# A change to a kernel

A Trainium2 kernel in Tile for eight cores. Each change is traced through the code before it is run; then its result is given, and at the end why.

## The inputs

From the reference program:

~~~python
kernel_name = 'mk_seq_preln_d1_jaxref_r4_5cbb7b'
_drawn_inputs = setup_float32
def setup_float32(seed: int=0):
    np.random.seed(seed)
    _w = jnp.asarray
    def _L0_attn_setup():
        import jax, jax.numpy as jnp
        import numpy as np
        B, S, E = (2, 1024, 256)
        H = 16
        W = 64
        def _chunk3(x):
            prev = jnp.pad(x[:, :-1], ((0, 0), (1, 0), (0, 0), (0, 0), (0, 0)))
            nxt = jnp.pad(x[:, 1:], ((0, 0), (0, 1), (0, 0), (0, 0), (0, 0)))
            return jnp.stack([prev, x, nxt], axis=-1)
        key = jax.random.key(0)
        ks = jax.random.split(key, 4)
        hs = jax.random.normal(ks[0], (B, S, E), jnp.float32)
        def lin(k):
            kw, kb = jax.random.split(k)
            return (jax.random.normal(kw, (E, E), jnp.float32) * 0.02, jax.random.normal(kb, (E,), jnp.float32) * 0.02)
        Wq, bq = lin(ks[1])
        Wk, bk = lin(ks[2])
        Wv, bv = lin(ks[3])
        return {'hidden_states': hs, 'Wq': Wq, 'bq': bq, 'Wk': Wk, 'bk': bk, 'Wv': Wv, 'bv': bv}
    _L0_attn_in = _L0_attn_setup()
    def _L0_ffn_setup():
        import jax, jax.numpy as jnp
        import numpy as np
        D = 256
        H = 1024
        E = 8
        TOPK = 2
        CAP_F = 1.25
        key = jax.random.key(0)
        ks = jax.random.split(key, 6)
        sc = 0.02
        return {'x': jax.random.normal(ks[0], (4, 512, D), jnp.float32), 'Wg': jax.random.normal(ks[1], (D, E), jnp.float32) * sc, 'bg': jnp.zeros((E,), jnp.float32), 'W1': jax.random.normal(ks[2], (E, D, H), jnp.float32) * sc, 'W2': jax.random.normal(ks[3], (E, D, H), jnp.float32) * sc, 'W3': jax.random.normal(ks[4], (E, H, D), jnp.float32) * sc}
    _L0_ffn_in = _L0_ffn_setup()
    _d = {'L0_attn_hidden_states': _L0_attn_in['hidden_states'], 'L0_attn_Wq': _L0_attn_in['Wq'], 'L0_attn_bq': _L0_attn_in['bq'], 'L0_attn_Wk': _L0_attn_in['Wk'], 'L0_attn_bk': _L0_attn_in['bk'], 'L0_attn_Wv': _L0_attn_in['Wv'], 'L0_attn_bv': _L0_attn_in['bv'], 'L0_ffn_Wg': _L0_ffn_in['Wg'], 'L0_ffn_bg': _L0_ffn_in['bg'], 'L0_ffn_W1': _L0_ffn_in['W1'], 'L0_ffn_W2': _L0_ffn_in['W2'], 'L0_ffn_W3': _L0_ffn_in['W3']}
    _x0 = _d['L0_attn_hidden_states']
    _d['L0_attn_hidden_states'] = jax.random.normal(jax.random.fold_in(jax.random.key(0), 1), (32, 512, 256), dtype=_x0.dtype)
    del _x0
    return _d
def setup_float32(seed=0):
    import zlib
    import numpy as np
    out = dict(_drawn_inputs(seed))
    spreads = {'L0_ffn_bg': (0.0, 0.749)}
    factors = {'L0_attn_Wq': 8.0,
     'L0_attn_bq': 8.0,
     'L0_attn_Wk': 8.0,
     'L0_attn_bk': 200.0,
     'L0_attn_bv': 2.787,
     'L0_ffn_Wg': 3.457,
     'L0_ffn_W1': 3.033,
     'L0_ffn_W2': 3.0,
     'L0_ffn_W3': 2.999}
    for name, (base, spread) in spreads.items():
        noise = np.random.default_rng([zlib.crc32(name.encode()), seed]).standard_normal(out[name].shape)
        drawn = base * np.exp(spread * noise) if base else spread * noise
        out[name] = jnp.asarray(drawn.astype(out[name].dtype))
    for name, factor in factors.items():
        out[name] = (out[name] * factor).astype(out[name].dtype)
    return out
def setup_inputs():
    return {k: jnp.asarray(v).astype(jnp.bfloat16) for k, v in setup_float32(0).items()}
~~~

## The kernel

This version passes the check below. Parts that the changes do not touch are left out, as marked.

~~~python
from contextlib import ExitStack
from itertools import chain
import concourse.bass as bass
import concourse.tile as tile
from concourse import mybir
from concourse.libnrt import PhysicalAddress, logical_to_physical_core_id
from concourse.masks import make_identity
from concourse.replica_groups import get_dma_mask_from_physical
from concourse.kernels.custom_comms.mesh import (
    tile_mesh_alltoall_device,
)
BF = mybir.dt.bfloat16
F16 = mybir.dt.float16
F32 = mybir.dt.float32
I32 = mybir.dt.int32
U32 = mybir.dt.uint32
ALU = mybir.AluOpType
ACTF = mybir.ActivationFunctionType
AX = mybir.AxisListType
NSTEP = 4
NE = 8
CAP = 2560
EPS = 1e-5
T1 = 2
PHASES = ((0, 1), (1, T1))
NPASS = -(-(18 - 1 - T1) // T1)
HALF = 1024
VS = 4096
RW = 304
BIG = 65536.0
DEN_LO = 1e-20
DEN_HI = 1e30
REDO = 32
GROUPS = [list(range(8))]
def input_shard_spec():
    return {}
def bc(ap, shape):
    return ap.to_broadcast(shape)
class K:
    def __init__(self, tc, ins, outs):
        self.tc = tc
        self.nc = tc.nc
        self.ins = ins
        self.out = outs[0]
    def consts(self, pool, psum):
        nc, ins = self.nc, self.ins
        self.ident = pool.tile([128, 128], F16, name="ident")
        make_identity(nc, self.ident[:])
        self.identb = identb = pool.tile([128, 128], BF, name="identb")
        make_identity(nc, identb[:])
        ones = pool.tile([128, 128], F16, name="ones")
        nc.vector.memset(ones[:], 1.0)
        self.ones = ones
        self.c128 = pool.tile([128, 128], F16, name="c128")
        nc.vector.memset(self.c128[:], 1.0 / 128)
        def mask(name, pattern, base, cm, op):
            m = pool.tile([128, 128], F16, name=name)
            nc.gpsimd.affine_select(m[:], ones[:], pattern, op, 0.0, base=base, channel_multiplier=cm)
            return m
# ... lines 60 to 62 left out
        le16b = pool.tile([128, 128], F16, name="le16b")
# ... lines 64 to 68 left out
        self.m_eq = pool.tile([128, 128], F16, name="m_eq")
        nc.vector.tensor_copy(self.m_eq[:], tri_strict[:])
        self.m_all0 = pool.tile([128, 128], F16, name="m_all0")
        p0 = pool.tile([128, 1], F32, name="p0")
        self.p0 = p0
        pi = pool.tile([128, 1], I32, name="pi")
        nc.gpsimd.iota(pi[:], [[0, 1]], base=0, channel_multiplier=1)
        pb = pool.tile([128, 1], I32, name="pb")
# ... lines 77 to 79 left out
        self.m_pre = pool.tile([128, 128], F16, name="m_pre")
        nc.vector.tensor_scalar(self.m_pre[:], lt16[:], p0[:], None, ALU.mult)
        po = pool.tile([128, 1], I32, name="po")
        nc.vector.tensor_single_scalar(po[:], pi[:], 16, ALU.bitwise_and)
        modd = pool.tile([128, 1], F32, name="modd")
        nc.vector.tensor_single_scalar(modd[:], po[:], 0.0, ALU.not_equal)
        meven = pool.tile([128, 1], F32, name="meven")
        nc.vector.tensor_single_scalar(meven[:], po[:], 0.0, ALU.is_equal)
        self.modd, self.meven = modd, meven
        self.iota8 = pool.tile([128, 8], U32, name="iota8")
        nc.gpsimd.iota(self.iota8[:], [[1, 8]], base=0, channel_multiplier=0)
        nc.vector.tensor_single_scalar(self.base_loc[:], self.iota8[:], float(VS), ALU.mult)
        self.floor1 = pool.tile([128, 8], F32, name="floor1")
        nc.vector.tensor_single_scalar(self.floor1[:], self.base_loc[:], 128.0, ALU.add)
        i128 = pool.tile([128, 128], I32, name="i128")
        nc.gpsimd.iota(i128[:], [[1, 128]], base=0, channel_multiplier=0)
        self.iota128 = pool.tile([128, 128], F16, name="iota128")
        nc.vector.tensor_copy(self.iota128[:], i128[:])
        ih = pool.tile([128, 8, 3], I32, name="ih")
        nc.gpsimd.iota(ih[:], [[VS // 128, 8], [1, 3]], base=0, channel_multiplier=0)
        self.hlist = pool.tile([128, 24], F16, name="hlist")
        self.hlist0 = pool.tile([128, 24], F16, name="hlist0")
        nc.gpsimd.tensor_copy(self.hlist0[:], ih[:].rearrange("p a b -> p (a b)"))
        nc.gpsimd.tensor_copy(self.hlist[:], self.hlist0[:])
        ni = pool.tile([128, 16], I32, name="ni")
        nc.gpsimd.iota(ni[:], [[512, 4], [16, 4]], base=0, channel_multiplier=1)
        p48 = pool.tile([128, 1], I32, name="p48")
        nc.vector.tensor_single_scalar(p48[:], pi[:], 4, ALU.arith_shift_right)
        p48f = pool.tile([128, 1], F32, name="p48f")
        nc.vector.tensor_single_scalar(p48f[:], p48[:], 48.0, ALU.mult)
        self.nidx = pool.tile([128, 16], F32, name="nidx")
        nc.vector.tensor_scalar(self.nidx[:], ni[:], p48f[:], None, ALU.add)
        self.trash = [pool.tile([128, 1], F32, name=f"trash{ph}") for ph in range(2)]
        for ph in range(2):
            nc.vector.tensor_single_scalar(self.trash[ph][:], pi[:], float(HALF * (ph + 1)), ALU.add)
        self.mhalf = pool.tile([128, 4], F32, name="mhalf")
        nc.gpsimd.memset(self.mhalf[:], -0.5)
        cnt = pool.tile([128, 2], I32, name="cnt")
        nc.gpsimd.iota(cnt[:, 0:1], [[0, 1]], base=0, channel_multiplier=1)
        nc.gpsimd.iota(cnt[:, 1:2], [[0, 1]], base=127, channel_multiplier=-1)
        cf = pool.tile([128, 2], F32, name="cf")
        nc.vector.tensor_copy(cf[:], cnt[:])
        ge1 = pool.tile([128, 2], F32, name="ge1")
        nc.vector.tensor_single_scalar(ge1[:], cf[:], 63.5, ALU.is_lt)
        z1 = pool.tile([128, 2], F32, name="z1")
# ... lines 125 to 130 left out
        for i, nm in enumerate(["Wq", "Wk", "Wv"]):
            w = pool.tile([128, 2, 256], BF, name="wld", bufs=2)
            nc.scalar.dma_start(w[:], ins["L0_attn_" + nm][:, :].rearrange("(t p) d -> p t d", p=128))
            ps = psum.tile([128, 2, 256], BF, name="tp", tag="tp")
# ... lines 135 to 139 left out
            o = pool.tile([128, 2, 256], BF, name="wT" + nm)
# ... lines 141 to 146 left out
        bq16 = pool.tile([128, 2], BF, name="bq16")
        nc.scalar.dma_start(
            bq16[:], ins["L0_attn_bq"][:].rearrange("(t p) -> p t", p=128), allow_slow_non_contiguous=True
        )
        self.bq = pool.tile([128, 2], F32, name="bq")
        nc.vector.tensor_single_scalar(self.bq[:], bq16[:], 0.25, ALU.mult)
        bk16 = pool.tile([128, 2], BF, name="bk16")
        nc.scalar.dma_start(
            bk16[:], ins["L0_attn_bk"][:].rearrange("(t p) -> p t", p=128), allow_slow_non_contiguous=True
        )
        bk32 = pool.tile([128, 2], F32, name="bk32")
        nc.vector.tensor_single_scalar(bk32[:], bk16[:], -1.0, ALU.mult)
        hm = pool.tile([128, 8], F32, name="hm")
        nc.gpsimd.memset(hm[:], 1.0)
        hm2 = pool.tile([128, 8], F32, name="hm2")
        nc.gpsimd.affine_select(hm2[:], hm[:], [[-16, 8]], ALU.is_ge, 0.0, base=0, channel_multiplier=1)
        hm3 = pool.tile([128, 8], F32, name="hm3")
        nc.gpsimd.affine_select(hm3[:], hm2[:], [[16, 8]], ALU.is_ge, 0.0, base=15, channel_multiplier=-1)
        self.BKn = pool.tile([128, 2, 8], F16, name="BKn")
        for g in range(2):
            nc.vector.tensor_scalar(self.BKn[:, g, :], hm3[:], bk32[:, g:g + 1], None, ALU.mult)
        self.bv = pool.tile([128, 256], BF, name="bv")
        nc.scalar.dma_start(self.bv[:], ins["L0_attn_bv"][:].unsqueeze(0).to_broadcast([128, 256]))
        self.bg = pool.tile([128, 8], BF, name="bg")
        nc.scalar.dma_start(self.bg[:], ins["L0_ffn_bg"][:].unsqueeze(0).to_broadcast([128, 8]))
        self.Wg = pool.tile([128, 2, 8], BF, name="Wg")
        nc.scalar.dma_start(self.Wg[:], ins["L0_ffn_Wg"][:, :].rearrange("(k p) e -> p k e", p=128))
    def load_weights(self, pool, es):
        nc, ins = self.nc, self.ins
        for e in es:
            w1 = pool.tile([128, 2, 1024], BF, name=f"W1_{e}", bufs=1)
            nc.sync.dma_start(w1[:], ins["L0_ffn_W1"][e].rearrange("(k p) h -> p k h", p=128))
            w2 = pool.tile([128, 2, 1024], BF, name=f"W2_{e}", bufs=1)
            nc.sync.dma_start(w2[:], ins["L0_ffn_W2"][e].rearrange("(k p) h -> p k h", p=128))
            w3 = pool.tile([128, 8, 256], BF, name=f"W3_{e}", bufs=1)
            nc.sync.dma_start(w3[:], ins["L0_ffn_W3"][e].rearrange("(k p) d -> p k d", p=128))
            self.W1.append(w1)
            self.W2.append(w2)
            self.W3.append(w3)
    def rstd(self, pool, mv, tag):
        nc = self.nc
        ve = pool.tile([128, 4], F32, name="ve", tag=tag + "ve")
        nc.vector.tensor_single_scalar(ve[:], mv[:, :, 1], EPS, ALU.add)
        r = pool.tile([128, 4], F32, name="rs", tag=tag + "rs")
        nc.gpsimd.tensor_tensor(r[:], ve[:], self.mhalf[:], ALU.pow)
        nb = pool.tile([128, 4], F32, name="nb", tag=tag + "nb")
        nc.gpsimd.tensor_tensor(nb[:], mv[:, :, 0], r[:], ALU.mult)
        nc.gpsimd.tensor_scalar(nb[:], nb[:], -1.0, None, ALU.mult)
        return ve, r, nb
    def load_x(self, j):
        nc = self.nc
        x = self.ins["L0_attn_hidden_states"]
        xt = self.apool.tile([128, 4, 256], BF, name=f"xt{j}", bufs=1)
        nc.sync.dma_start(
            xt[:], x[bass.ds(self.pid + 8 * j, 1), :, :].rearrange("b (t p) d -> p (b t) d", p=128)
        )
        self.xt.append(xt)
    def norm1(self, j):
        nc, pool = self.nc, self.apool
        xt = self.xt[j]
        st = pool.tile([128, 4, 6], F32, name="st")
        mv = pool.tile([128, 4, 2], F32, name="mv")
        for h in range(2):
            for t in (2 * h, 2 * h + 1):
                nc.vector.bn_stats(st[:, t, :], xt[:, t, :])
            for t in (2 * h, 2 * h + 1):
                nc.vector.bn_aggr(mv[:, t, :], st[:, t, :])
# ... lines 214 to 217 left out
        xh = pool.tile([128, 4, 256], F16, name=f"xh{j % 3}", bufs=1)
        self.xh.append(xh)
        for t in range(4):
            nc.gpsimd.tensor_scalar(
                xh[:, t, :], xt[:, t, :], rs[:, t:t + 1], nb[:, t:t + 1], ALU.mult, ALU.add
            )
        yield
        yield
    def front(self, j, safe=False):
        nc, pool = self.nc, self.apool
        xt, xh = self.xt[j], self.xh[j]
        yield
        xT = pool.tile([128, 2, 576], F16, name="xT", bufs=1)
        tp = self.transposes(xh, self.pp, "pj")
        yield
        nc.vector.tensor_copy(xT[:, :, 0:512], tp[:])
        nc.vector.tensor_copy(xT[:, :, 512:576], xT[:, :, 0:64])
        yield
        QT = pool.tile([128, 2, 512], F16, name="QT")
        Kb = pool.tile([128, 2, 8, 2, 64], F16, name="Kb")
        pad = self.pad[j % 2]
        Vb = self.Vb[j % 2]
        self.fr.append((xt, QT, Kb, Vb, pad))
        for g in range(2):
            pss = []
            for W in (self.WqT, self.WkT):
                ps = self.pp.tile([128, 512], F32, name="pj", tag="pj")
# ... lines 245 to 250 left out
            Kr = pool.tile([128, 512], F16, name="Kr")
# ... lines 252 to 258 left out
        for w2 in range(2):
            pss = []
            for w in (2 * w2, 2 * w2 + 1):
                sh = w // 2
                ps = self.pp.tile([128, 2, 256], F32, name="pj", tag="pj")
                for ci in range(2):
                    c = 4 * (w % 2) + 2 * ci + sh
                    for k in range(2):
# ... lines 267 to 269 left out
                        )
                    nc.tensor.matmul(ps[:, ci, :], self.c128[:], self.bv[:], start=False, stop=True)
                pss.append(ps)
            yield
            for w, ps in zip((2 * w2, 2 * w2 + 1), pss):
                sh = w // 2
                for par in range(2):
                    lo = par * 64
                    c = 4 * (w % 2) + sh + par
                    src = ps[lo:lo + 64, :, :].rearrange("p c (r q d) -> p c r q d", q=2, d=16)[:, :, :, par, :]
                    copy = nc.scalar.copy
                    if c < 6:
                        copy(Vb[lo:lo + 64, c:c + 3:2, :, par * 17:par * 17 + 16], src)
                    else:
                        for ci in range(2):
                            copy(Vb[lo:lo + 64, (c + 2 * ci) % 8, :, par * 17:par * 17 + 16], src[:, ci])
            yield
        ps = self.pp.tile([128, 2, 16], F32, name="pj", tag="pj")
        for mi, m in ((0, 0), (1, 3)):
            for g in range(2):
                nc.tensor.matmul(
                    ps[:, mi, g * 8:(g + 1) * 8], QT[:, g, m * 128:(m + 1) * 128], self.BKn[:, g, :],
                    start=True, stop=True,
                )
        yield
# ... lines 295 to 299 left out
    def scores(self, j, g, k):
        nc = self.nc
        xt, QT, Kb, Vb, pad = self.fr[j]
        P = self.P[g]
        lo = 128 if k == 0 else 64
        hi = 384 if k == 3 else 448
        tiles = [self.psS.tile([128, 2, 512], F32, name=f"S{h}", tag=f"S{h}") for h in range(2)]
        for h in range(2):
            for ci in range(2):
# ... lines 309 to 314 left out
                for r in (2 * h, 2 * h + 1):
                    nc.tensor.matmul(
                        tiles[h][:, r % 2, base:base + (q1 - q0)],
                        Kb[r * 32:(r + 1) * 32, g, c, :, :],
                        QT[r * 32:(r + 1) * 32, g, q0:q1],
                        start=True,
                        stop=True,
                    )
            nc.scalar.activation(P[:, 2 * h:2 * h + 2, k, lo:hi], tiles[h][:, :, lo:hi], ACTF.Exp)
    def pv(self, j, g, m):
        nc, pool = self.nc, self.apool
        xt, QT, Kb, Vb, pad = self.fr[j]
        P = self.P[g]
        if g == 0 and m == 0:
            self.at.append(pool.tile([128, 4, 256], F32, name="at"))
            self.dn.append(pool.tile([128, 64], F32, name="dn"))
        po = self.po.tile([128, 136], F32, name="po", tag="po")
        for r in range(4):
            srcs = [(P[:, r, m, 128:256], 2 * m), (P[:, r, m, 256:384], 2 * m + 1)]
            if m > 0:
                srcs.append((P[:, r, m - 1, 384:512], 2 * m - 1))
            if m < 3:
                srcs.append((P[:, r, m + 1, 0:128], 2 * m + 2))
            for i, (l, c) in enumerate(srcs):
                nc.tensor.matmul(
                    po[:, r * 34:(r + 1) * 34], l, Vb[:, c, g * 4 + r, :], start=(i == 0), stop=(i == len(srcs) - 1)
                )
        self.evac = (j, g, m, po)
    def finish_pv(self):
        if self.evac is None:
            return
        nc, pool = self.nc, self.apool
        j, g, m, po = self.evac
        self.evac = None
        at, dn, pad = self.at[j], self.dn[j], self.fr[j][4]
        pov = po[:].rearrange("p (h d) -> p h d", d=17)
        rec = dn[:, (m * 2 + g) * 8:(m * 2 + g + 1) * 8]
        if m in (0, 3):
            den = pool.tile([128, 8], F32, name="den")
# ... lines 354 to 360 left out
        nc.vector.tensor_tensor(
            at[:, m, g * 128:(g + 1) * 128].rearrange("p (h d) -> p h d", d=16),
            pov[:, :, 0:16],
            rec.unsqueeze(2).to_broadcast([128, 8, 16]),
            ALU.mult,
        )
    def attention(self):
        nc, E = self.nc, mybir.EngineType
        with self.tc.manual_schedule(engines={E.PE, E.Activation, E.DVE, E.Pool}):
            self.evac = None
            for j in range(2):
                for _ in self.norm1(j):
                    pass
                if j == 0:
                    for _ in self.front(0):
                        pass
            self.load_weights(self.wts, range(NE - 1))
            nc.sync.dma_start(self.yy[0][HALF:HALF + 128, :], self.zt[:])
            for i in list(range(8)) + [16]:
                nc.sync.dma_start(self.yy[1][i * 128:(i + 1) * 128, :], self.zt[:])
            norms = chain(self.norm1(2), self.norm1(3))
            fronts, posts, i = [], [], 0
            def run(gens):
                return [p for p in gens if next(p, 0) is None]
            while i < 8 * NSTEP + 4:
                if i % 8 == 2 and i < 8 * NSTEP - 8:
                    fronts.append(self.front(i // 8 + 1))
                if i % 8 == 1 and 8 < i < 8 * NSTEP + 4:
                    posts.append(self.post(i // 8 - 1))
                self.finish_pv()
                posts, fronts = run(posts), run(fronts)
                if i < 8 * NSTEP:
                    j, r = divmod(i, 8)
                    self.scores(j, r // 4, r % 4)
                if 4 <= i < 8 * NSTEP + 4:
                    j, r = divmod(i - 4, 8)
                    self.pv(j, r // 4, r % 4)
# ... lines 398 to 403 left out
    def drain(self):
        while self.posts:
            self.posts = [p for p in self.posts if next(p, 0) is None]
    def transposes(self, src, pool, tag):
        nc = self.nc
        ps = pool.tile([128, 2, 512], F16, name="tp", tag=tag)
        for t in range(4):
            for k in range(2):
                nc.tensor.transpose(
                    ps[:, k, t * 128:(t + 1) * 128], src[:, t, k * 128:(k + 1) * 128], self.ident[:]
                )
        return ps
    def post(self, j):
        nc, pool = self.nc, self.apool
        last = j == NSTEP - 1
        xt, x1, dn = self.xt[j], self.at[j], self.dn[j]
        st = pool.tile([128, 4, 6], F32, name="st2")
        mv = pool.tile([128, 4, 2], F32, name="mv2")
        lag = 1 if last else 2
        for t in range(4 + lag):
# ... lines 424 to 427 left out
            if t < 4:
                nc.gpsimd.tensor_tensor(x1[:, t, :], x1[:, t, :], xt[:, t, :], ALU.add)
            if t < 3 + lag:
                yield
        ve, rs, nb = self.rstd(pool, mv, "b")
        snd = pool.tile([128, 4, RW], F16, name="snd")
# ... lines 434 to 442 left out
        gd = pool.tile([128, 2, 64], F32, name="gd")
        bad = pool.tile([128, 1], F32, name="bad")
        nc.vector.tensor_single_scalar(gd[:, 0, :], dn[:], 1.0 / DEN_HI, ALU.is_ge)
        nc.vector.scalar_tensor_tensor(gd[:, 1, :], dn[:], 1.0 / DEN_LO, gd[:, 0, :], ALU.is_le, ALU.mult)
        nc.vector.tensor_reduce(bad[:], gd[:, 1, :], AX.X, ALU.min)
        nc.vector.tensor_scalar(
# ... lines 449 to 456 left out
        xT = pool.tile([128, 2, 512], F16, name="x2T", bufs=1)
        tp = self.transposes(snd, self.po, "po")
        nc.vector.tensor_mul(mv[:, :, 1], ve[:], rs[:])
        nc.vector.tensor_copy(snd[:, :, 300:302], mv[:])
# ... lines 461 to 468 left out
        pg = self.po.tile([128, 4, 8], F32, name="pg", tag="po")
# ... lines 470 to 475 left out
        lg = pool.tile([128, 4, 8], F32, name="lg")
        nc.vector.tensor_tensor(lg[:], pg[:], self.bg[:].unsqueeze(1).to_broadcast([128, 4, 8]), ALU.add)
        mx = pool.tile([128, 4, 8], F32, name="mx")
        mi = pool.tile([128, 4, 8], U32, name="mi")
# ... lines 480 to 483 left out
        dv = pool.tile([128, 4], F32, name="dv")
# ... lines 485 to 492 left out
        th = pool.tile([128, 4], F32, name="th")
# ... lines 494 to 497 left out
        pc = self.po.tile([128, 5, 9], F32, name="pc", tag="po")
# ... lines 499 to 515 left out
        rcv = self.apool.tile([128, 4, RW], F16, name="rcv")
        tile_mesh_alltoall_device(
            self.tc, rcv[:], snd[:], "R (S p) t f -> S (R p) t f", replica_groups=GROUPS
        )
        if not last:
# ... lines 521 to 524 left out
        S = [128, 4, 8]
        pr = self.po.tile([128, 7, 9], F32, name="pr", tag="po")
        for t in range(4):
            for u in range(4):
                m = self.m_le if u < t else (self.m_eq if u == t else self.m_lt)
                nc.tensor.matmul(pr[:, t, 0:8], m[:], rcv[:, u, 256:264], start=(u == 0), stop=(u == 3))
        nc.tensor.matmul(pr[:, 5, :], self.m_pre[:], rcv[:, 0, 291:300], start=True, stop=True)
        for u in range(4):
            nc.tensor.matmul(pr[:, 4, 0:8], self.ones[:], rcv[:, u, 256:264], start=(u == 0), stop=(u == 3))
        nc.tensor.matmul(pr[:, 6, :], self.m_all0[:], rcv[:, 0, 291:300], start=True, stop=True)
        vals = self.vals[:, j]
        for a in range(2):
# ... lines 537 to 539 left out
        slot = pool.tile(S, F32, name="slot")
        gp = pool.tile([128, 8], F32, name="gp")
        seq = pool.tile(S, F32, name="seq")
# ... lines 543 to 549 left out
        prod = pool.tile([128, 2, 4, 8], F32, name="prod")
# ... lines 551 to 554 left out
        ia = pool.tile([128, 8], F32, name="ia")
        nc.vector.tensor_reduce(ia[:], prod[:].rearrange("p c t e -> p (c t) e"), AX.X, ALU.add)
        ii = pool.tile([128, 8], I32, name="ii")
        nc.vector.tensor_copy(ii[:], ia[:])
        hl = pool.tile([128, 2, 8], I32, name="hl")
# ... lines 560 to 570 left out
        pi = self.po.tile([128, 2, 24], F32, name="pi", tag="po")
# ... lines 572 to 577 left out
        for ph in range(0 if j < 2 else 1, 2):
            for t in range(4):
                nc.sync.dma_start(self.nview(self.xin[ph], j, t), rcv[:, t, 0:256])
        if j == 1:
            self.finish_route(0)
        ms = pool.tile([128, 4, 2], F32, name="ms")
        nc.vector.tensor_add(ms[:], rcv[:, :, 300:302], rcv[:, :, 302:304])
        res = pool.tile([128, 4, 256], BF, name="res", bufs=1)
# ... lines 586 to 589 left out
        for t in range(4):
            nc.sync.dma_start(self.nview(self.yy[j // 2], j, t), res[:, t, :])
    def invert(self, pool, pi, hf, vals):
        nc = self.nc
        eq = pool.tile([128, 8, 24], F16, name="eq")
# ... lines 595 to 598 left out
        oh = pool.tile([128, 8, 2, 24], F16, name="oh", bufs=1)
# ... lines 600 to 603 left out
        for i in range(8):
            ol = pool.tile([128, 128], F16, name="ol", bufs=8)
# ... lines 606 to 609 left out
    def nview(self, d, j, t):
        return d[j * 512:(j + 1) * 512, :].rearrange("(r t p) f -> t r p f", r=8, t=4)[t]
    def finish_route(self, ph):
        nc = self.nc
        i0, nt = PHASES[ph]
        n = NE * nt
        src = self.info[:].rearrange("p a (e i) -> p a e i", e=NE)[:, :, :, i0:i0 + nt]
        f = self.cst.tile([128, 2, NE, nt], F32, name=f"inf{ph}")
        nc.vector.tensor_copy(f[:], src)
        f2 = f[:].rearrange("p a e i -> p a (e i)")
        gidx = self.cst.tile([128, n], I32, name=f"gidx{ph}")
        didx = self.cst.tile([128, n], I32, name=f"didx{ph}")
        d = self.cst.tile([128, n], F32, name=f"d{ph}")
        z = self.cst.tile([128, n], F32, name=f"z{ph}")
        nc.vector.tensor_copy(gidx[:], f2[:, 0])
        nc.vector.tensor_single_scalar(z[:], f2[:, 1], 0.0, ALU.is_equal)
        nc.vector.tensor_scalar(d[:], f2[:, 0], -1.0, self.trash[ph][:], ALU.mult, ALU.add)
        nc.vector.tensor_mul(d[:], d[:], z[:])
        nc.vector.tensor_add(didx[:], d[:], f2[:, 0])
        self.idx[ph] = (gidx, didx, f2)
    def ffn(self, ph, e):
        nc, pool = self.nc, self.fpool
        i0, nt = PHASES[ph]
        N = nt * 128
        gidx, didx, inf = self.idx[ph]
        xr = pool.tile([128, nt, 256], F16, name="xr", tag=f"xr{ph}", bufs=3)
        for i in range(nt):
            nc.gpsimd.indirect_dma_start(
                xr[:, i, :],
                None,
                self.xin[ph][:, :],
                bass.IndirectOffsetOnAxis(ap=gidx[:, e * nt + i:e * nt + i + 1], axis=0),
            )
        ps = self.ptf.tile([128, 2, N], F16, name="ftp", tag="ftp")
        for i in range(nt):
            for k in range(2):
                nc.tensor.transpose(
                    ps[:, k, i * 128:(i + 1) * 128], xr[:, i, k * 128:(k + 1) * 128], self.ident[:]
                )
        XT = pool.tile([128, 2, N], F16, name="XT", tag=f"XT{ph}")
        nc.vector.tensor_copy(XT[:], ps[:])
        h = pool.tile([128, 8, N], BF, name="h", tag=f"h{ph}")
        U = 512 // N
        for u in range(8 // U):
            pa = self.pab.tile([128, U, N], F32, name="pa", tag="pa")
            pb = self.pab.tile([128, U, N], F32, name="pb", tag="pb")
            for p, W in ((pa, self.W1[e]), (pb, self.W2[e])):
                for v in range(U):
                    hh = u * U + v
                    for k in range(2):
                        nc.tensor.matmul(
                            p[:, v, :], W[:, k, hh * 128:(hh + 1) * 128], XT[:, k, :], start=(k == 0), stop=(k == 1)
                        )
            sl = pool.tile([128, U, N], F32, name="sl", tag="sl")
            nc.scalar.activation(sl[:], pa[:], ACTF.Silu)
            nc.vector.tensor_tensor(h[:, u * U:(u + 1) * U, :], sl[:], pb[:], ALU.mult)
        for i in range(nt):
            py = self.pyp.tile([128, 256], F32, name="py", tag="py")
            for hh in range(8):
                nc.tensor.matmul(
                    py[:], h[:, hh, i * 128:(i + 1) * 128], self.W3[e][:, hh, :], start=(hh == 0), stop=(hh == 7)
                )
            c = e * nt + i
            y = pool.tile([128, 256], BF, name="y", tag="y", bufs=4)
            nc.scalar.activation(y[:], py[:], ACTF.Copy, scale=inf[:, 1, c:c + 1])
            nc.gpsimd.indirect_dma_start(
                self.yy[ph][:, :],
                bass.IndirectOffsetOnAxis(ap=didx[:, c:c + 1], axis=0),
                y[:],
                None,
                compute_op=ALU.add,
            )
    def run(self):
        nc, tc = self.nc, self.tc
        self.pid = nc.sync.partition_id()
        with ExitStack() as outer:
            def sb(name, bufs=1, st=outer):
                return st.enter_context(tc.sbuf_pool(name=name, bufs=bufs))
            def pm(name, bufs=1, st=outer):
                return st.enter_context(tc.psum_pool(name=name, bufs=bufs))
            self.cst = cst = sb("cst")
            dram = outer.enter_context(tc.tile_pool(name="dram", bufs=1, space=bass.MemoryType.DRAM))
            self.xin = [dram.tile([HALF * (p + 1), 256], F16, name=f"xin{p}") for p in range(2)]
            self.yy = [dram.tile([HALF * (p + 1) + 128, 256], BF, name=f"yy{p}") for p in range(2)]
            self.hf = cst.tile([128, NSTEP, 2, 8], F32, name="hf")
            self.vals = cst.tile([128, NSTEP, 2, 4, 2], F16, name="vals")
            self.info = cst.tile([128, 2, 24], F32, name="info")
            self.idx = [None, None]
            self.base_loc = cst.tile([128, 8], F32, name="base_loc")
            self.base_glb = cst.tile([128, 9], F32, name="base_glb")
            nc.vector.memset(self.base_glb[:], 0.0)
            with tc.psum_pool(name="pt0", bufs=1) as pt0:
                self.consts(cst, pt0)
            self.zt = cst.tile([128, 256], BF, name="zt")
            nc.gpsimd.memset(self.zt[:], 0.0)
            with ExitStack() as mid:
                self.wts = sb("wts", 1, mid)
                self.W1, self.W2, self.W3 = [], [], []
                self.apool = sb("att", 2, mid)
                self.po = pm("po", 2, mid)
                with ExitStack() as inn:
                    ap1 = sb("att1", 1, inn)
                    self.psS, self.pp = pm("psS", 1, inn), pm("pp", 2, inn)
                    self.P = [ap1.tile([128, 4, 4, 512], BF, name=f"P{g}") for g in range(2)]
                    self.Vb = [ap1.tile([128, 8, 8, 34], F16, name=f"Vb{g}") for g in range(2)]
                    self.pad = [ap1.tile([128, 2, 16], F32, name=f"pad{g}") for g in range(2)]
                    for g in range(2):
                        nc.gpsimd.memset(self.P[g][:, :, :, 0:64], 0.0)
                        nc.gpsimd.memset(self.P[g][:, :, :, 448:512], 0.0)
                        nc.gpsimd.memset(self.Vb[g][:], 0.0)
                        nc.gpsimd.memset(self.Vb[g][0:64, :, :, 16:17], 1.0)
                        nc.gpsimd.memset(self.Vb[g][64:128, :, :, 33:34], 1.0)
                    self.xt, self.xh, self.fr, self.at, self.dn = [], [], [], [], []
                    for j in range(NSTEP):
                        self.load_x(j)
                    self.attention()
                with ExitStack() as inn:
                    self.ffn_pools(sb, pm, inn)
                    self.drain()
                    for e in range(NE):
                        self.ffn(0, e)
                    self.finish_route(1)
                    code = self.overflow()
                    for e in range(NE):
                        self.ffn(1, e)
                n = nc.values_load(code[0:1, 0:1], min_val=0, max_val=NPASS + REDO)
                with tc.If(n > 0):
                    with tc.If(n < REDO):
                        self.extra(n, sb, pm)
                    with tc.If(n >= REDO):
                        self.redo(sb, pm)
            with tc.sbuf_pool(name="fin", bufs=1) as fp:
                fa = fp.tile([128, 8, 4096], BF, name="fa")
                self.gather0(fa)
                ov = self.out.rearrange("b (t r p) d -> r (b t) (p d)", r=8, p=16)
                with tc.If(self.pid == 0):
                    for r in range(8):
                        nc.sync.dma_start(ov[r], fa[:, r, :])
    def ffn_pools(self, sb, pm, st):
        self.fpool = sb("ffn", 2, st)
        self.pab, self.ptf, self.pyp = pm("pab", 2, st), pm("ptf", 1, st), pm("pyp", 1, st)
        for w in (self.W1, self.W2, self.W3):
            del w[NE - 1:]
        self.load_weights(self.fpool, [NE - 1])
    def redo(self, sb, pm):
        nc, tc = self.nc, self.tc
        nc.vector.tensor_single_scalar(self.base_loc[:], self.iota8[:], float(VS), ALU.mult)
        nc.vector.memset(self.base_glb[:], 0.0)
        nc.vector.tensor_copy(self.hlist[:], self.hlist0[:])
        for i in range(8):
            nc.sync.dma_start(self.yy[1][i * 128:(i + 1) * 128, :], self.zt[:])
        self.xh, self.fr, self.at, self.dn = [], [], [], []
        with ExitStack() as inn:
            ap1 = sb("att2", 1, inn)
            self.spool = sb("safe", 2, inn)
            self.pp, self.psr = pm("pp", 2, inn), pm("psr", 2, inn)
            self.Vb = [ap1.tile([128, 8, 8, 34], F16, name=f"Vb{g}") for g in range(2)]
            self.pad = [ap1.tile([128, 2, 16], F32, name=f"pad{g}") for g in range(2)]
            self.Ps = [ap1.tile([128, 4, 128], BF, name=f"Ps{g}") for g in range(2)]
            self.nopad = ap1.tile([128, 2], F32, name="nopad")
            nc.vector.tensor_scalar(self.nopad[:], self.haspad[:], -1.0, 3e38, ALU.add, ALU.mult)
            for g in range(2):
                nc.gpsimd.memset(self.Ps[g][:, 0, 64:128], 0.0)
                nc.gpsimd.memset(self.Ps[g][:, 3, 0:64], 0.0)
                nc.gpsimd.memset(self.Vb[g][:], 0.0)
                nc.gpsimd.memset(self.Vb[g][0:64, :, :, 16:17], 1.0)
                nc.gpsimd.memset(self.Vb[g][64:128, :, :, 33:34], 1.0)
            for j in range(NSTEP):
                for gen in (self.norm1(j), self.front(j, True)):
                    for _ in gen:
                        pass
                self.safe_attention(j)
                for _ in self.post(j):
                    pass
        with ExitStack() as inn:
            self.ffn_pools(sb, pm, inn)
            for e in range(NE):
                self.ffn(0, e)
            self.finish_route(1)
            code = self.overflow()
            for e in range(NE):
                self.ffn(1, e)
        n = nc.values_load(code[0:1, 0:1], min_val=0, max_val=NPASS + REDO)
        self.extra(n & (REDO - 1), sb, pm)
    def extra(self, n, sb, pm):
        with ExitStack() as inn:
            self.ffn_pools(sb, pm, inn)
            with self.tc.For_i(0, n):
                self.extra_pass()
    def safe_attention(self, j):
        nc, pool = self.nc, self.spool
        xt, QT, Kb, Vb, pad = self.fr[j]
        mx = pool.tile([128, 4, 16], F32, name="smx")
        for m in range(4):
            c0, c1 = max(0, 2 * m - 1), min(8, 2 * m + 3)
            for g in range(2):
                for r in range(4):
                    rows, h = slice(r * 32, (r + 1) * 32), g * 8 + 2 * r
                    ps = self.psr.tile([128, c1 - c0, 2, 64], F32, name="sr", tag="sr")
                    nc.tensor.matmul(
                        ps[:].rearrange("p c q i -> p (c q i)"), QT[rows, g, m * 128:(m + 1) * 128],
                        Kb[rows, g, c0:c1, :, :].rearrange("p c q i -> p (c q i)"), start=True, stop=True,
                    )
                    for half in range(2):
                        hs = slice(half * 64, half * 64 + 64)
                        a0 = max(0, 2 * m - 1 + half) - c0
                        a1 = min(8, 2 * m + 2 + half) - c0
                        nc.vector.tensor_reduce(
                            mx[hs, m, h:h + 2], ps[hs, a0:a1].rearrange("p c q i -> p q c i"), AX.XY, ALU.max
                        )
        for i in range(2):
            pm = pool.tile([128, 16], F32, name="spm")
            nc.vector.tensor_scalar(pm[:], pad[:, i], self.nopad[:, i:i + 1], None, ALU.add)
            nc.vector.tensor_max(mx[:, 3 * i], mx[:, 3 * i], pm[:])
        nm = pool.tile([128, 2, 4, 16], BF, name="snm")
        nc.vector.tensor_single_scalar(nm[:, 0], mx[:], -1.0, ALU.mult)
        res = pool.tile([128, 4, 16], F32, name="sres")
# ... lines 827 to 833 left out
        self.at.append(self.apool.tile([128, 4, 256], F32, name="at"))
        self.dn.append(self.apool.tile([128, 64], F32, name="dn"))
        for m in range(4):
            for g in range(2):
                po = self.po.tile([128, 136], F32, name="po", tag="po")
                for r in range(4):
                    rows, h = slice(r * 32, (r + 1) * 32), g * 8 + 2 * r
                    L = pool.tile([128, 2, 2, 64], BF, name="sL")
                    nc.vector.tensor_copy(L[:], nm[:, :, m, h:h + 2].unsqueeze(3).to_broadcast([128, 2, 2, 64]))
                    P = self.Ps[r % 2]
                    ps = self.psr.tile([128, 4, 128], F32, name="sk", tag="sk")
                    cs = [(i, 2 * m - 1 + i) for i in range(4) if 0 <= 2 * m - 1 + i < 8]
                    for i, c in cs:
                        nc.tensor.matmul(
                            ps[:, i, :], Kb[rows, g, c, :, :], QT[rows, g, m * 128:(m + 1) * 128],
                            start=True, stop=False,
                        )
                        for a in range(2):
                            nc.tensor.matmul(
                                ps[:, i, :], L[:, a].rearrange("p q i -> p (q i)"), self.identb[:],
                                start=False, stop=(a == 1),
                            )
                    for i, c in cs:
                        lo, hi = (0, 64, 128)[i == 3:][0], 64 if i == 0 else 128
                        nc.scalar.activation(P[:, i, lo:hi], ps[:, i, lo:hi], ACTF.Exp)
                    for i, c in cs:
                        nc.tensor.matmul(
                            po[:, r * 34:(r + 1) * 34], P[:, i, :], Vb[:, c, g * 4 + r, :],
                            start=(i == cs[0][0]), stop=(i == cs[-1][0]),
                        )
                self.evac = (j, g, m, po)
                self.finish_pv()
    def overflow(self):
        nc, pool = self.nc, self.fpool
        ti = pool.tile([128, 3, NSTEP, 8], I32, name="ti", bufs=1)
        nc.vector.tensor_copy(ti[:, 0], self.hf[:, :, 0, :])
        nc.vector.tensor_single_scalar(ti[:, 1], ti[:, 0], 31, ALU.bitwise_and)
        tf = pool.tile([128, 2, NSTEP * 8], F32, name="tf", bufs=1)
        nc.vector.tensor_copy(tf[:, 0], ti[:, 1].rearrange("p j i -> p (j i)"))
        nc.vector.tensor_scalar(
            tf[:, 1].rearrange("p (j i) -> p j i", j=NSTEP), self.hf[:, :, 0, :], 256.0, -64.0, ALU.is_ge, ALU.mult
        )
        nc.vector.tensor_add(tf[:, 0], tf[:, 0], tf[:, 1])
        hit = pool.tile([128, NPASS], F16, name="hit", bufs=1)
        junk = pool.tile([128, NSTEP * 8], F32, name="junk", bufs=1)
        for p in range(NPASS):
            nc.vector.tensor_single_scalar(junk[:], tf[:, 0], 1 + T1 + T1 * p - 0.5, ALU.is_ge)
            with nc.allow_low_precision("counts up to 32"):
                nc.vector.tensor_reduce(hit[:, p:p + 1], junk[:], AX.X, ALU.max)
        ps = self.pyp.tile([128, NPASS], F32, name="po_hit", tag="py")
        nc.tensor.matmul(ps[:], self.ones[:], hit[:], start=True, stop=True)
        need = pool.tile([128, NPASS + 1], F32, name="need", bufs=1)
        nc.vector.tensor_single_scalar(need[:, 0:NPASS], ps[:], 0.5, ALU.is_ge)
        nc.vector.tensor_reduce(need[:, NPASS:], need[:, 0:NPASS], AX.X, ALU.add)
        bad = pool.tile([128, 1], F32, name="badg", bufs=1)
        nc.vector.tensor_scalar(bad[:], self.base_glb[:, 8:9], 0.5, float(REDO), ALU.is_ge, ALU.mult)
        over = self.cst.tile([128, 1], I32, name="over")
        nc.vector.tensor_add(over[:], need[:, NPASS:], bad[:])
        return over
    def extra_pass(self):
        nc, pool = self.nc, self.fpool
        nc.vector.tensor_single_scalar(self.hlist[:], self.hlist[:], float(T1), ALU.add)
        pi = self.pyp.tile([128, 2, 24], F32, name="pi2", tag="py")
        for j in range(NSTEP):
            self.invert(pool, pi, self.hf[:, j], self.vals[:, j])
            if j == 0:
                nc.vector.tensor_copy(self.info[:], pi[:])
            else:
                nc.vector.tensor_tensor(self.info[:], pi[:], self.info[:], ALU.add)
        self.finish_route(1)
        for e in range(NE):
            self.ffn(1, e)
    def gather0(self, fa):
        tc = self.tc
        lo = [y[0:HALF, :].rearrange("(p i) f -> p (i f)", p=64) for y in self.yy]
        hi = self.yy[1][HALF:2 * HALF, :].rearrange("(p i) f -> p (i f)", p=64)
        with tc.collective(replica_groups=GROUPS, shared_outs=[fa[:]], sems=1) as cc:
            for arm in tc.SwitchCoreId([mybir.EngineType.Pool], n=256):
                me = arm.logical % 8
                phys = [logical_to_physical_core_id(arm.logical - me + r, arm.node_id_4) for r in range(8)]
                masks = [get_dma_mask_from_physical(p, phys[0]) for p in phys]
                to = PhysicalAddress.from_phys(phys[0])
                cc.remote_dma_fused([
                    bass.RemoteDMATransfer(
                        dma_engine_mask=masks[me], srcs=lo, alu_op=1,
                        dsts=[bass.Dst(fa[0:64, me, :], rid=to.rid, pnc=to.pnc, write_sem=cc.sems[0].sem)],
                    )
                ])
                cc.remote_dma_fused([
                    bass.RemoteDMATransfer(
                        dma_engine_mask=masks[me], srcs=[hi], alu_op=0,
                        dsts=[bass.Dst(fa[64:128, me, :], rid=to.rid, pnc=to.pnc, write_sem=cc.sems[0].sem)],
                    )
                ])
                if me == 0:
                    cc.wait_inc(cc.sems[0], 2 * sum(m.bit_count() for m in masks), acquire=[fa[:]])
def kernel(tc, ins, outs):
    K(tc, ins, outs).run()
~~~

## The check

Each version is built for the chip and then run in the instruction-level simulator with its race detector on. The run must end, and the outputs must be finite and agree with the reference within bounds. A version can fail by a data race, a semaphore race, a deadlock, NaN or inf, wrong values, a read of memory that it has not written, or a refusal by the build. The simulator fills memory that was never written with NaN and refuses most reads of bytes that still belong to an earlier tile. Tile gives a tile its slot at its first write; tiles of one tag take their slots in the order in which the code first writes them, while other ready work may be reordered; a deadlock over slots is found when the kernel is built.

## Change 1, to the kernel above

~~~diff
--- before.py
+++ after.py
@@ -732,19 +732,54 @@
                     code = self.overflow()
                     for e in range(NE):
                         self.ffn(1, e)
-                n = nc.values_load(code[0:1, 0:1], min_val=0, max_val=NPASS + REDO)
-                with tc.If(n > 0):
+            n = nc.values_load(code[0:1, 0:1], min_val=0, max_val=NPASS + REDO)
+            with tc.If(n == 0, preferred_fallthrough_block=True) as cmp:
+                self.tail()
+            with cmp.Else():
+                with ExitStack() as again:
+                    self.wts = sb("wts2", 1, again)
+                    self.apool = sb("att3", 2, again)
+                    self.po = pm("po2", 2, again)
+                    self.W1, self.W2, self.W3 = [], [], []
+                    self.load_weights(self.wts, range(NE - 1))
                     with tc.If(n < REDO):
                         self.extra(n, sb, pm)
                     with tc.If(n >= REDO):
                         self.redo(sb, pm)
-            with tc.sbuf_pool(name="fin", bufs=1) as fp:
-                fa = fp.tile([128, 8, 4096], BF, name="fa")
-                self.gather0(fa)
-                ov = self.out.rearrange("b (t r p) d -> r (b t) (p d)", r=8, p=16)
-                with tc.If(self.pid == 0):
-                    for r in range(8):
-                        nc.sync.dma_start(ov[r], fa[:, r, :])
+                self.tail()
+    def tail(self):
+        nc, tc = self.nc, self.tc
+        with tc.sbuf_pool(name="fin", bufs=1) as fp:
+            fa = fp.tile([128, 8, 4096], BF, name="fa")
+            NQ = 4
+            with tc.collective(replica_groups=GROUPS, shared_outs=[fa[:]], sems=NQ) as cc:
+                for arm in tc.SwitchCoreId([mybir.EngineType.Pool], n=256):
+                    me = arm.logical % 8
+                    phys = [logical_to_physical_core_id(arm.logical - me + r, arm.node_id_4) for r in range(8)]
+                    masks = [get_dma_mask_from_physical(p, phys[0]) for p in phys]
+                    to = PhysicalAddress.from_phys(phys[0])
+                    for q in range(NQ):
+                        rows = slice(q * 512, (q + 1) * 512)
+                        cc.remote_dma_fused([
+                            bass.RemoteDMATransfer(
+                                dma_engine_mask=masks[me],
+                                srcs=[y[rows, :].rearrange("(p i) f -> p (i f)", i=16) for y in self.yy[q // 2:]],
+                                alu_op=1 - q // 2,
+                                dsts=[bass.Dst(
+                                    fa[32 * q:32 * q + 32, me, :], rid=to.rid, pnc=to.pnc, write_sem=cc.sems[q].sem
+                                )],
+                            )
+                        ])
+                    if me == 0:
+                        for q in range(NQ):
+                            cc.wait_inc(
+                                cc.sems[q], sum(m.bit_count() for m in masks), acquire=[fa[32 * q:32 * q + 32]]
+                            )
+            ov = self.out.rearrange("b (t r p) d -> (b t) r (p d)", r=8, p=16)
+            with tc.If(self.pid == 0):
+                for q in range(NQ):
+                    rows = slice(32 * q, 32 * q + 32)
+                    nc.sync.dma_start(ov[rows], fa[rows])
     def ffn_pools(self, sb, pm, st):
         self.fpool = sb("ffn", 2, st)
         self.pab, self.ptf, self.pyp = pm("pab", 2, st), pm("ptf", 1, st), pm("pyp", 1, st)
@@ -758,7 +793,9 @@
         nc.vector.tensor_copy(self.hlist[:], self.hlist0[:])
         for i in range(8):
             nc.sync.dma_start(self.yy[1][i * 128:(i + 1) * 128, :], self.zt[:])
-        self.xh, self.fr, self.at, self.dn = [], [], [], []
+        self.xt, self.xh, self.fr, self.at, self.dn = [], [], [], [], []
+        for j in range(NSTEP):
+            self.load_x(j)
         with ExitStack() as inn:
             ap1 = sb("att2", 1, inn)
             self.spool = sb("safe", 2, inn)
@@ -903,29 +940,5 @@
         self.finish_route(1)
         for e in range(NE):
             self.ffn(1, e)
-    def gather0(self, fa):
-        tc = self.tc
-        lo = [y[0:HALF, :].rearrange("(p i) f -> p (i f)", p=64) for y in self.yy]
-        hi = self.yy[1][HALF:2 * HALF, :].rearrange("(p i) f -> p (i f)", p=64)
-        with tc.collective(replica_groups=GROUPS, shared_outs=[fa[:]], sems=1) as cc:
-            for arm in tc.SwitchCoreId([mybir.EngineType.Pool], n=256):
-                me = arm.logical % 8
-                phys = [logical_to_physical_core_id(arm.logical - me + r, arm.node_id_4) for r in range(8)]
-                masks = [get_dma_mask_from_physical(p, phys[0]) for p in phys]
-                to = PhysicalAddress.from_phys(phys[0])
-                cc.remote_dma_fused([
-                    bass.RemoteDMATransfer(
-                        dma_engine_mask=masks[me], srcs=lo, alu_op=1,
-                        dsts=[bass.Dst(fa[0:64, me, :], rid=to.rid, pnc=to.pnc, write_sem=cc.sems[0].sem)],
-                    )
-                ])
-                cc.remote_dma_fused([
-                    bass.RemoteDMATransfer(
-                        dma_engine_mask=masks[me], srcs=[hi], alu_op=0,
-                        dsts=[bass.Dst(fa[64:128, me, :], rid=to.rid, pnc=to.pnc, write_sem=cc.sems[0].sem)],
-                    )
-                ])
-                if me == 0:
-                    cc.wait_inc(cc.sems[0], 2 * sum(m.bit_count() for m in masks), acquire=[fa[:]])
 def kernel(tc, ins, outs):
     K(tc, ins, outs).run()
~~~

### Trace

1. Hunks in order.
 - `run`: `values_load` moves out of the `mid` stack. `If(n > 0)` becomes `If(n == 0)` holding `tail()`, with an `Else` that opens `wts2`, `att3`, `po2`, reloads seven experts, runs `extra` or `redo`, then calls `tail()`.
 - `tail`: replaces `gather0`. Four transfers per core instead of two, four semaphores instead of one, four output stores instead of eight.
 - `redo`: `self.xt` is emptied and `load_x` runs for four steps.
 - `gather0` is deleted. Its only printed caller is the deleted tail of `run`.

2. Does `code` survive the close of `mid`? `overflow` ends with `over = self.cst.tile([128, 1], I32, name="over")`. `cst` is entered on `outer`, so its slot is live at `values_load`. The writer is `nc.vector.tensor_add(over[:], ...)`, and Tile tracks that dependency. Closed by the `self.cst.tile` line.

3. Are the tiles used in the `Else` live ones? After `mid` closes, `wts`, `att` and `po` are gone.
 - `self.wts`, `self.apool`, `self.po` are rebound before any use. `self.W1, self.W2, self.W3 = [], [], []` then `load_weights(self.wts, range(NE - 1))` gives indices 0 to 6.
 - `ffn_pools` runs `del w[NE - 1:]`, which on length 7 removes nothing, then appends index 7. In `redo` it runs again through `extra`: length 8 is cut to 7 and refilled. `W1[e]` is right for e = 0 to 7.
 - `redo` calls `norm1(j)`, which reads `self.xt[j]`. The old tiles belonged to `att`; the new lines clear the list and `load_x(j)` writes `xt0` to `xt3` in `att3`. `post` also reads `self.xt[j]`, again the new tile.
 - `vals`, `hf`, `info`, `zt`, `base_loc`, `base_glb` and the masks printed are from `cst`. Parts of `norm1`, `front`, `post`, `safe_attention` are left out; their printed reads fit.

4. PSUM in the `Else`. For `extra`: `po2` opens no tile of its own there; even at two banks, `pab` has pa and pb at two buffers (4), `ptf` 1, `pyp` 1, total 8. For `redo`: `po` 2, `pj` 2, `sr` and `sk` 4, total 8. This fits the eight banks. In SBUF, `wts2` is 7 × 12 KiB as `wts` was, and `att3` holds a subset of the tags `att` held; there is no growth.

5. Source shapes in `tail`. q = 0: `rows` = 0:512, `self.yy[0:]` gives two sources, `alu_op` 1. q = 1: rows 512:1024, two sources, 1. q = 2: rows 1024:1536, `self.yy[1:]`, one source, 0. q = 3: rows 1536:2048, one source, 0. `yy[0]` has 1152 rows and `yy[1]` 2176, so all are inside, and the trash rows (1024 up in `yy[0]`, 2048 up in `yy[1]`) are not sent.
 Each is `(p i) f -> p (i f)` with i = 16, hence [32, 4096], matching `fa[32 * q:32 * q + 32, me, :]`. The flag is integer: 1 − 0 and 1 − 1.

6. Are all source bytes written? `attention` zeroes `yy[1][i*128:(i+1)*128]` for i 0 to 7 and 16. `post` writes `res` to `self.nview(self.yy[j // 2], j, t)`: j = 0, 1 into `yy[0]` rows 0 to 1023, j = 2, 3 into `yy[1]` rows 1024 to 2047. Rows 0 to 1023 therefore sum `yy[0]` with `yy[1]`, and the rest come from `yy[1]` alone. The scatters from `ffn` also accumulate here; ordering to the remote read goes through Tile's access history on the DRAM tiles. Coverage is whole.

7. Output mapping. `nview` orders rows in a step as (r t p): row = j·512 + s·64 + t·16 + p for sequence 8j + s. Partition = row / 16 = 32j + 4s + t = 4b + t. First: b = 0, t = 0 gives 0. Middle: b = 9, t = 2 gives 38, row 608 = 512 + 64 + 32. Last: b = 31, t = 3 gives 127.
 The new view is `(b t) r (p d)`; t steps 128 rows and b steps 512 = 4·128, so the merge is legal. `ov[rows]` is [32, 8, 4096] and `fa[rows]` is [32, 8, 4096], with `me` on dim 1 against r. The old `r (b t) (p d)` with `fa[:, r, :]` addressed the same bytes.

8. Semaphore counts. Old: two transfers on one semaphore, wait `2 * sum(...)`. New: one transfer per core on `cc.sems[q]`, wait `sum(m.bit_count() ...)`. The old constant shows one increment per mask bit per transfer, so the sums agree. Could q = 1 increments meet the q = 0 wait? No: each q has its own `sems[q]`, which is the separation the Trainium skill's DMA page recommends for transfers in flight together.
 Core 0 waits on all four before the stores, and each `acquire` covers 32 partitions; the union is all 128, in the ranges stored.

9. Is the store legal? SBUF partition comes from dim 0, rows of 32; later dims are inside the partition. Runs are 64 KiB, 32 per store, far under the descriptor limit the DMA page gives. `fa` is 64 KiB per partition and opens after `mid` or `again` has closed.

10. Can cores take different branches? `n` comes from each core's own `hf` and from the flag in `base_glb[:, 8:9]`, and the `If` tail and `Else` tail are separate collectives. Should one core have n = 0 and another n in 1 to 8, the semaphores or ready signals of the two might not pair. Does it occur on the checked data? Total routes are 16384·2, the cap is 2560 per expert, and each core holds an eighth of every sequence, about 320 kept. Room is 1 + 2 tiles, 384. A spread near 16 puts the limit about four deviations out, so n = 0 on all cores is expected. The route code is partly left out, so this is an estimate. `redo` already ran a collective inside an `If`, through `post`.

11. Builder checks. `Else` directly follows its `If`. `preferred_fallthrough_block` is a keyword not seen elsewhere in the code; nothing printed refutes it. The nested `If(self.pid == 0)` is as before, and sequential reuse of the pool name `fin` matches the reuse of `ffn`.

12. Weighing. No certain fault was found. The riskiest new access is core 0's store of `fa[rows]` after four remote writes, closed by `cc.wait_inc(cc.sems[q], sum(...), acquire=[fa[32 * q:32 * q + 32]])`. The remaining doubt is a mixed branch, which would hang. The forecast is a pass.

Verdict before the run: it passes the check (chance of passing: 80 in 100).

### Result

The version passed the check.

## Why change 1 passed

A near version deadlocked:

~~~text
concourse.bass_interp.DeadlockException: Deadlock detected!
Core 0, ins I-3861, BassTilePoolBoundary (release boundary of pool att) from kernel.py::705 deadlocked waiting for instruction I-10412, InstTensorTensor from kernel.py::429 to complete in instruction I-3861
Core 0, ins I-3861, BassTilePoolBoundary (release boundary of pool att) from kernel.py::705 deadlocked waiting for instruction I-9485, InstTensorScalarPtr from kernel.py::221 to complete in instruction I-3861
Core 0, ins I-3861, BassTilePoolBoundary (release boundary of pool att) from kernel.py::705 deadlocked waiting for instruction I-8354, InstTensorScalarPtr from kernel.py::221 to complete in instruction I-3861
[cut]
~~~

From that version to this one:

~~~diff
--- before.py
+++ after.py
@@ -794,5 +794,7 @@
         for i in range(8):
             nc.sync.dma_start(self.yy[1][i * 128:(i + 1) * 128, :], self.zt[:])
-        self.xh, self.fr, self.at, self.dn = [], [], [], []
+        self.xt, self.xh, self.fr, self.at, self.dn = [], [], [], [], []
+        for j in range(NSTEP):
+            self.load_x(j)
         with ExitStack() as inn:
             ap1 = sb("att2", 1, inn)
~~~

The place most easily broken is `redo`. Change 1 closes `mid`, and with it the pool `att`, before the `Else`. `norm1` and `post` still reach their input through `self.xt[j]`, a Python list that would otherwise name tiles of the closed pool.

The new lines prevent that: `self.xt, self.xh, self.fr, self.at, self.dn = [], [], [], [], []`, then `self.load_x(j)` for four steps. `load_x` takes `xt{j}` from the rebound `self.apool` (`att3`).

The near version lacked exactly those lines. Its message has the release boundary of `att` waiting for InstTensorScalarPtr I-8354 and I-9485 and InstTensorTensor I-10412. Counted from the marks for left-out lines, its line 221 is the `nc.gpsimd.tensor_scalar` on `xt` in `norm1`, and its line 429 is the add of `xt[:, t, :]` in `post`. The boundary needs every reader to complete, yet those readers write tiles of `att3`, and by default a pool on the bytes of a released pool waits for all of that pool's users.

Half of the deciding rule comes from the message: a pool's release waits for all accesses to its tiles; the other half is that a later pool on those bytes waits for them too, so a late access that needs the later pool closes a cycle. `BassTilePoolBoundary` suggests that Tile found the cycle while building, so likely no program existed. Before the change, `redo` stood inside `mid`, so `att` was still open and the old list was valid.

The gather also holds: each quarter has its own semaphore, count and `acquire` range.

On a chip. No chip run of this version is shown, and a pass in the simulator leaves that open.

The trace in hindsight. Step 3 decided it: "the new lines clear the list and `load_x(j)` writes `xt0` to `xt3` in `att3`". Step 12 ranks the store as riskiest instead.

Step 8 is false in "Core 0 waits on all four before the stores": `cc.wait_inc` executes nothing by default. Each store's own data wait is only for the count whose `acquire` covers its 32 partitions.

Step 12 is false in "after four remote writes": a store reads one quarter, written by eight remote writes, one per core; all four quarters take 32.

Step 11 is false in "The nested `If(self.pid == 0)` is as before": the condition is the same, but before the change that `If` stood inside no other, and now it and the gather stand inside the `If` and the `Else` on `n`.

Step 10's "spread near 16" is a guess beside left-out routing lines; step 12's "would hang" is also a guess, not run. Step 3 partly rests on left-out lines. The pass settles `preferred_fallthrough_block` and that the `Else` builds, not that any core enters it.

To carry over. When a block is moved out of a pool's scope, follow every Python list or attribute it reads back to the pool that made the tile, and check that each one whose pool has closed is refilled from an open pool before the first read.
